# A change to a kernel

A Trainium2 kernel in raw Bass. Each change is traced through the code before it is run; then its result is given, and at the end why.

## The inputs

From the reference program:

~~~python
kernel_name = 'mk_gnn_ffn_d1_gnn_r32_2986a3'
~~~

The reference program's inputs, by name, type and shape:

~~~text
x: float32 [10000, 768]
src: int32 [10000]
dst: int32 [10000]
L0_gnn_W1: float32 [768, 2048]
L0_gnn_a1_src: float32 [4, 512]
L0_gnn_a1_dst: float32 [4, 512]
L0_gnn_b1: float32 [2048]
L0_gnn_W2: float32 [2048, 768]
L0_gnn_a2_src: float32 [1, 768]
L0_gnn_a2_dst: float32 [1, 768]
L0_gnn_b2: float32 [768]
L0_ffn_w_fc: float32 [96, 768]
L0_ffn_b_fc: float32 [96]
L0_ffn_w_proj: float32 [768, 96]
L0_ffn_b_proj: float32 [768]
L0_ffn_alpha_e: float32 [3]
L0_ffn_alpha_r: float32 [3]
~~~

## The kernel

This version passes the check below. Parts that the changes do not touch are left out, as marked.

~~~python
from contextlib import ExitStack
import numpy as np
import concourse.bass as bass
from concourse import mybir
ALU = mybir.AluOpType
ACT = mybir.ActivationFunctionType
AX = mybir.AxisListType
F32 = mybir.dt.float32
F32R = mybir.dt.float32r
F16 = mybir.dt.float16
I32 = mybir.dt.int32
N = 10000
# ... lines 13 to 26 left out
WPS = SN // WN
# ... lines 28 to 48 left out
    def link(self, ins):
        self.put(ins)
        self.wait()
class Mem:
# ... lines 53 to 58 left out
    def sb(self, name, shape, dt=F32):
        return self.ctx.enter_context(self.nc.sbuf_tensor(f"{self.tag}_{name}", shape, dt))
    def ps(self, name, shape, dt=F32):
        return self.ctx.enter_context(self.nc.psum_tensor(f"{self.tag}_{name}", shape, dt))
    def sem(self, name):
        self.sems.append(self.nc.alloc_semaphore(f"{self.tag}_{name}"))
        return self.sems[-1]
def row_parts(rows):
    cut = rows // 16 * 16
# ... lines 68 to 78 left out
def stage_constants(nc, c):
    with ExitStack() as ctx:
# ... lines 81 to 84 left out
        def _(pool):
# ... lines 86 to 94 left out
def stage_normalise(nc, c, io, dr):
    with ExitStack() as ctx:
# ... lines 97 to 136 left out
        def _(sp):
            def hold(sem, value):
                sp.wait_ge(sem, value)
                sp.sem_inc(held, 1)
# ... lines 141 to 143 left out
            def store_logits(s, b):
                hold(logit_ready, s + 1)
                for lo, hi in row_parts(TN):
                    sp.dma_start(l_rows[s, lo:hi], logit[lo:hi, b].rearrange("p t k -> p (t k)")).then_inc(logits_out[b], 16)
            def step(s, b, j):
                hold(hi_ready, NT * s + NT)
                hold(lo_ready, len(VECTOR_LOWS) * (s + 1))
                hold(pool_lo_ready, len(POOL_LOWS) * (s + 1))
                for lo, hi in row_parts(TN):
                    sp.dma_start(t_rows[s, lo:hi], parts[lo:hi, b].rearrange("p t k d -> p (t k d)")).then_inc(stored[b], 16)
                if within(s + NB):
                    hold(turned, NT * s + NT)
# ... lines 156 to 173 left out
        def _(pool):
# ... lines 175 to 189 left out
        def _(dve):
            PER = 2 * NT + NT + 4
            def statistics(u, b, j):
                q = Chain(dve, chain, PER * u)
                dve.wait_ge(xin[b], 32 * (j + 1))
                for t in range(NT):
                    for half in range(2):
                        q.put(nc.vector.bn_stats(stats[:, t, half], xb[:, b, t, half * (D // 2):(half + 1) * (D // 2)]))
# ... lines 198 to 240 left out
            for k in range(DC):
                dve.wait_ge(weights, 16 * (DC + 2))
                for side, a in ((0, asrc), (1, adst)):
                    for h in range(HEADS):
                        cols = slice(h * HID, h * HID + HID)
# ... lines 246 to 256 left out
        def _(act):
# ... lines 258 to 278 left out
        def _(pe):
# ... lines 280 to 317 left out
class Weights:
# ... lines 319 to 329 left out
        self.edges, self.before = m.sb("edges", [EP, NW // 8, EC]), m.sb("before", [EP, NW])
# ... lines 331 to 353 left out
    def parts(self, which):
# ... lines 355 to 359 left out
        for i in range(self.PIECES):
            at = slice(i * step, i * step + step)
            yield i, hi[:, at], lo[:, at], self.raw[:, at]
    def scalar(self, act):
        for which in range(2):
            act.wait_ge(self.scale_ready, which + 1)
            for _, hi, _, raw in self.parts(which):
# ... lines 367 to 400 left out
        ch.link(nc.vector.tensor_tensor_scan(out=self.row[:, 1:NW + 1], data0=self.zero[:], data1=self.count[:], initial=0.0,
                                             op0=ALU.add, op1=ALU.add))
# ... lines 403 to 451 left out
def stage_softmax(nc, c, io, table, rec, heads, extra=None, tag="sm"):
    H = heads
    with ExitStack() as ctx:
# ... lines 455 to 479 left out
        def _(sp):
# ... lines 481 to 498 left out
        def _(pool):
# ... lines 500 to 502 left out
            for idx, out, sem in ((src, gsrc, got_src), (dst, gdst, got_dst)):
                for k in range(EC):
                    nc.gpsimd.indirect_dma_start(out[:, k, :], None, table[:, :], bass.IndirectOffsetOnAxis(
                        ap=idx[:, k:k + 1], axis=0), bounds_check=N - 1, oob_is_err=False).then_inc(sem, 16)
        @block.vector
        def _(dve):
# ... lines 509 to 535 left out
            def scan(out, gate, x, op0, op1, neutral, backward):
# ... lines 537 to 553 left out
                at = slice(1, EP + 1)
# ... lines 555 to 587 left out
        def _(act):
# ... lines 589 to 594 left out
        def _(pe):
# ... lines 596 to 608 left out
    at = 2 * (k - MASKS_CHUNK)
# ... lines 610 to 619 left out
    before = lambda w: table_value(eng, c, CHUNKS + w, MAX_CHUNKS)
    return before(first + count) > before(first)
def windows_with_extras(eng, c, first, count, chunk, any_of_them=None):
    before = lambda w: table_value(eng, c, CHUNKS + w, MAX_CHUNKS)
# ... lines 624 to 629 left out
def load_extra_slots(nc, sp, c, rec, slots, sem, w, k):
    start = table_value(sp, c, w, E) + (k - table_value(sp, c, CHUNKS + w, MAX_CHUNKS)) * XE + WE
    start = nc.s_assert_within(start, 0, E, skip_runtime_bounds_check_because="a chunk starts at an edge of its window")
    for half in range(2):
        sp.dma_start(slots[XE * half:XE * half + XE, :], rec[bass.ds(start, XE), :]).then_inc(sem, 16)
def extra_slot_math(nc, ch, slots, rel, far, off, idx, idx_ready, w, heads):
    edges, nodes = slice(0, XE), slice(XE, 2 * XE)
    ch.link(nc.vector.tensor_tensor(rel[:], slots[:, 9:10], off, ALU.add))
    ch.link(nc.vector.tensor_scalar(far[:], rel[:], float(WN), FAR, ALU.is_ge, ALU.mult))
    nc.vector.tensor_tensor(idx[edges, :], slots[edges, 10:11], far[edges, :], ALU.add).then_inc(idx_ready, 1)
    nc.vector.tensor_tensor(idx[nodes, :], slots[nodes, 9:10], far[nodes, :], ALU.add).then_inc(idx_ready, 1)
    ch.put(nc.vector.tensor_copy(w[edges, :], slots[edges, 0:heads]))
    ch.link(nc.vector.tensor_scalar(w[nodes, :], slots[nodes, 4:4 + heads], slots[nodes, 8:9], None, ALU.subtract))
def stage_layers(nc, c, io, dr):
    with ExitStack() as ctx:
# ... lines 645 to 649 left out
        rel, far, own = m.sb("rel", [128, WPS]), m.sb("far", [128, WPS]), m.sb("own", [128, WPS])
# ... lines 651 to 655 left out
        idx = m.sb("idx", [128, WPS], I32)
# ... lines 657 to 667 left out
        look = m.ps("look", [128, WPS, 5])
        (init, posed, slots_in, idx_ready, mask_ready, looked, a_ready, z_done, zh_ready, zl_ready, p1_done, ex_ready,
         y_ready, g_ready, gh_ready, gl_ready, tile_done, h2a, h2b, chain, setup, held, paused,
         xslots_free, xslots_in, xidx_ready, xgathered, xa_ready, xz_done, xz_added, xchain) = (m.sem(n) for n in (
             "init", "posed", "slots_in", "idx_ready", "mask_ready", "looked", "a_ready", "z_done", "zh_ready", "zl_ready",
# ... lines 673 to 675 left out
        gathered = [m.sem(f"gathered{b}") for b in range(2)]
# ... lines 677 to 681 left out
        def _(sp):
# ... lines 683 to 715 left out
        def _(pool):
            nc.gpsimd.iota(posi[:], pattern=[[1, 128]], base=-WE, channel_multiplier=0).then_inc(posed, 1)
            nc.gpsimd.iota(idx[:, 0:1], pattern=[[0, 1]], base=-WE, channel_multiplier=1).then_inc(posed, 1)
            def hold(sem, value):
                pool.wait_ge(sem, value)
                pool.sem_inc(held, 1)
            pool.wait_ge(posed, 2)
            def gather(q, first):
                hold(idx_ready, q + 1)
                for i in range(WPS):
                    if not (first and i < 2):
                        hold(z_done, 3 * (WPS * q + i - 1))
                    nc.gpsimd.indirect_dma_start(rows[:, i % 2, :], None, dr.parts[:, :], bass.IndirectOffsetOnAxis(
                        ap=idx[:, i:i + 1], axis=0), bounds_check=N - 1, oob_is_err=False).then_inc(gathered[i % 2], 16)
            def extra_chunk(i, w, k):
                hold(xidx_ready, 2 * k + 2)
# ... lines 732 to 739 left out
        def _(dve):
# ... lines 741 to 747 left out
            ch.link(nc.vector.tensor_copy(place[:], idx[:, 0:1]))
# ... lines 749 to 763 left out
            def slot_math(qc, q, first):
                dve.wait_ge(slots_in, 16 * WPS * (q + 1))
                if not first:
                    for b in range(2):
                        dve.wait_ge(gathered[b], 16 * (WPS // 2) * q)
                qc.put(nc.vector.tensor_tensor(rel[:], slots[:, :, 9], woff[:], ALU.add))
                qc.link(nc.vector.tensor_tensor(own[:], slots[:, :, 10], wself[:], ALU.add))
                qc.put(nc.vector.tensor_scalar(woff[:], woff[:], step_off[:, 0:1], None, ALU.add))
                qc.put(nc.vector.tensor_scalar(wself[:], wself[:], step_self[:, 0:1], None, ALU.add))
                qc.put(nc.vector.tensor_scalar(xoff[:], xoff[:], float(-SN), None, ALU.add))
                qc.link(nc.vector.tensor_scalar(far[:], rel[:], float(WN), FAR, ALU.is_ge, ALU.mult))
                nc.vector.tensor_tensor(idx[:], own[:], far[:], ALU.add).then_inc(idx_ready, 1)
            def window_mask(q, i, first):
                if not (first and i < 2):
                    dve.wait_ge(looked, WPS * q + i - 1)
                nc.vector.tensor_scalar(mask[:, i % 2], pos[:], rel[:, i:i + 1], None, ALU.is_equal).then_inc(mask_ready, 1)
            def weights(qc, q):
                dve.wait_ge(looked, WPS * (q + 1))
                qc.link(nc.vector.tensor_tensor(w[:], slots[:, :, 0:HEADS], look[:, :, 4:5].broadcast_to([128, WPS, HEADS]),
                                                ALU.subtract))
                qc.link(nc.vector.tensor_tensor(w[:], w[:], look[:, :, 0:HEADS], ALU.add))
                qc.link(nc.vector.tensor_scalar(wh[:], w[:], SA, None, ALU.mult))
                qc.link(nc.vector.scalar_tensor_tensor(out=wl[:], in0=w[:], scalar=SA, in1=wh[:], op0=ALU.mult,
                                                       op1=ALU.subtract))
            def spread(qc, q, i, first):
                if not (first and i < 2):
                    dve.wait_ge(z_done, 3 * (WPS * q + i - 1))
                qc.link(nc.vector.tensor_scalar(near[:, i % 2], pos[:, WE:], rel[:, i:i + 1], None, ALU.is_equal))
# ... lines 792 to 836 left out
            def body(s, first, last):
                q = s + 1
                gc = Chain(dve, chain, KC * s)
                qc = Chain(dve, setup, q * per + ch.n)
                for k in range(KC):
# ... lines 842 to 846 left out
                    if k == ROWS_CHUNK:
                        slot_math(qc, q, False)
                    if k == ROWS_CHUNK + 1:
                        qc.wait()
                    for i in masks_beside(k):
                        window_mask(q, i, False)
                    if k == WEIGHTS_CHUNK:
                        weights(qc, q)
                    if k in (WEIGHTS_CHUNK + 1, WEIGHTS_CHUNK + 2):
                        spread(qc, q, k - WEIGHTS_CHUNK - 1, False)
                elu_low(s, KC - 1)
                extras = None if last else has_extras(dve, c, WPS * q, WPS)
                for what, n in second_phase():
                    if what == "window" and not last:
                        low_parts(q, n)
                        if n + 2 < WPS:
                            spread(qc, q, n + 2, False)
# ... lines 864 to 872 left out
                assert last or qc.n == per, qc.n
            qc = Chain(dve, setup, ch.n)
            slot_math(qc, 0, True)
            qc.wait()
            for i in range(WPS):
                window_mask(0, i, True)
            weights(qc, 0)
            spread(qc, 0, 0, True)
            spread(qc, 0, 1, True)
            for i in range(WPS):
                low_parts(0, i)
                if i + 2 < WPS:
                    spread(qc, 0, i + 2, True)
            assert qc.n == per, qc.n
# ... lines 887 to 892 left out
        def _(act):
# ... lines 894 to 930 left out
        def _(pe):
            pe.wait_ge(init, 2)
            def look_up(q, i):
                pe.wait_ge(mask_ready, WPS * q + i + 1)
                pe.matmul(look[:, i], mask[:, i % 2], slots[:, i, 4:9], start=True, stop=True).then_inc(looked, 1)
# ... lines 936 to 942 left out
            def window(q, i, first):
                pe.wait_ge(gathered[i % 2], 16 * (WPS // 2) * q + 16 * (i // 2 + 1))
# ... lines 945 to 958 left out
            def body(s, first, last):
                q = s + 1
                pe.wait_ge(zl_ready, 3 * WPS * (s + 1))
                for k in range(KC):
# ... lines 963 to 968 left out
                    for d in range(DC):
                        cols = slice(128 * k, 128 * k + 128)
# ... lines 971 to 979 left out
                for g in range(STEPS):
# ... lines 981 to 992 left out
                    nodes = slice(TN * t, TN * t + 128)
# ... lines 994 to 1011 left out
            with pe.Fori(1, NS - 1) as s:
                body(s, False, False)
            body(NS - 1, False, True)
def stage_extra_rows(nc, c, io, dr):
    with ExitStack() as ctx:
        m = Mem(nc, ctx, "more")
        slots, rows, acc = m.sb("slots", [128, REC]), m.sb("rows", [128, D]), m.sb("acc", [WN, D])
        rel, far, idx, w_ = m.sb("rel", [128, 1]), m.sb("far", [128, 1]), m.sb("idx", [128, 1], I32), m.sb("w", [128, 1])
        offi, off = m.sb("offi", [128, NW], I32), m.sb("off", [128, NW])
        posi, pos, att = m.sb("posi", [128, 128], I32), m.sb("pos", [128, 128]), m.sb("att", [128, 128])
        pa, pb = m.ps("pa", [128, 512]), m.ps("pb", [128, D - 512])
        (posed, copied, slots_free, slots_in, acc_in, idx_ready, gathered, att_ready, summed, added, stored, chain,
         held) = (m.sem(n) for n in ("posed", "copied", "slots_free", "slots_in", "acc_in", "idx_ready", "gathered",
                                     "att_ready", "summed", "added", "stored", "chain", "held"))
        block = ctx.enter_context(nc.Block())
        COPIES = 4
        any_chunk = lambda eng: eng.If(table_value(eng, c, CHUNKS + NW, MAX_CHUNKS) > 0)
        @block.sync
        def _(sp):
            def chunk(i, w, k):
                sp.wait_ge(slots_free, k + 1)
                sp.sem_inc(held, 1)
                load_extra_slots(nc, sp, c, dr.rec2, slots, slots_in, w, k)
                part = bass.ds(WN * w, WN)
                sp.dma_start(acc[:], dr.x_more[part, :]).then_inc(acc_in, 16)
                sp.wait_ge(added, k + 1)
                sp.sem_inc(held, 1)
                sp.dma_start(dr.x_more[part, :], acc[:]).then_inc(stored, 16)
                sp.wait_ge(stored, 16 * k + 16)
                sp.sem_inc(held, 1)
            with any_chunk(sp):
                for n in range(COPIES):
                    part = slice(n * (N // COPIES), (n + 1) * (N // COPIES))
                    sp.dma_start(dr.x_more[part, :], io["x"][part, :]).then_inc(copied, 16)
                sp.wait_ge(copied, 16 * COPIES)
                windows_with_extras(sp, c, 0, NW, chunk)
        @block.gpsimd
        def _(pool):
            def chunk(i, w, k):
                pool.wait_ge(idx_ready, 2 * k + 2)
                pool.sem_inc(held, 1)
                nc.gpsimd.indirect_dma_start(rows[:, :], None, dr.h2[:, :], bass.IndirectOffsetOnAxis(ap=idx[:, 0:1], axis=0),
                                             bounds_check=N - 1, oob_is_err=False).then_inc(gathered, 16)
            with any_chunk(pool):
                nc.gpsimd.iota(posi[:], pattern=[[1, 128]], base=0, channel_multiplier=0).then_inc(posed, 1)
                nc.gpsimd.iota(offi[:], pattern=[[-WN, NW]], base=0, channel_multiplier=0).then_inc(posed, 1)
                windows_with_extras(pool, c, 0, NW, chunk)
        @block.vector
        def _(dve):
            def chunk(i, w, k):
                ch = Chain(dve, chain, 4 * k + 4)
                dve.wait_ge(slots_in, 32 * k + 32)
                extra_slot_math(nc, ch, slots, rel, far, off[:, bass.ds(w, 1)], idx, idx_ready, w_, 1)
                nc.vector.memset(far[:], 0.0).then_inc(slots_free, 1)
                nc.vector.tensor_scalar(att[:], pos[:], rel[:, 0:1], w_[:, 0:1], ALU.is_equal, ALU.mult).then_inc(att_ready, 1)
                dve.wait_ge(summed, k + 1)
                dve.wait_ge(acc_in, 16 * k + 16)
                nc.vector.tensor_tensor(acc[:, 0:512], acc[:, 0:512], pa[0:WN, :], ALU.add)
                nc.vector.tensor_tensor(acc[:, 512:D], acc[:, 512:D], pb[0:WN, :], ALU.add).then_inc(added, 1)
                assert ch.n == 4, ch.n
            with any_chunk(dve):
                ch = Chain(dve, chain)
                ch.put(nc.vector.memset(rows[:], 0.0))
                dve.wait_ge(posed, 2)
                ch.put(nc.vector.tensor_copy(pos[:], posi[:]))
                ch.put(nc.vector.tensor_copy(off[:], offi[:]))
                ch.link(nc.vector.memset(far[:], 0.0))
                nc.vector.memset(rel[:], 0.0).then_inc(slots_free, 1)
                windows_with_extras(dve, c, 0, NW, chunk)
        @block.tensor
        def _(pe):
            def chunk(i, w, k):
                pe.wait_ge(att_ready, k + 1)
                pe.wait_ge(gathered, 16 * k + 16)
                pe.matmul(pa[:], att[:], rows[:, 0:512], start=True, stop=True)
                pe.matmul(pb[:], att[:], rows[:, 512:D], start=True, stop=True).then_inc(summed, 1)
                pe.wait_ge(added, k + 1)
            with any_chunk(pe):
                windows_with_extras(pe, c, 0, NW, chunk)
OT = 2 * WN
# ... lines 1092 to 1100 stand in the diff
EMBEDS = (384, 576, D)
PARTS = (slice(0, EMBEDS[0]), slice(EMBEDS[0], EMBEDS[1]), slice(EMBEDS[1], EMBEDS[2]))
assert F <= 2 * EMBEDS[0]
def stage_output(nc, c, io, dr):
    with ExitStack() as ctx:
        m = Mem(nc, ctx, "out")
        wfc, wpr = m.sb("wfc", [F, D]), m.sb("wpr", [128, DC, F])
        w0, w1 = m.sb("w0", [128, DC, F]), m.sb("w1", [F + 1, D])
        b0, b2 = m.sb("b0", [F, 1]), m.sb("b2", [OT, D])
        bp = m.sb("bp", [1, D])
        ae, ar, pairs, coef = m.sb("ae", [128, 3]), m.sb("ar", [128, 3]), m.sb("pairs", [128, 3]), m.sb("coef", [128, 3])
        x = m.sb("x", [OT, GT, D])
        xn = m.sb("xn", [OT, 2, D])
        xt = m.sb("xt", [128, 2, DC, OT])
        rows = m.sb("rows", [128, RB, D])
        slots = m.sb("slots", [128, GW, REC])
        names = ("rel", "far", "own", "woff", "wself", "w", "rel_now", "w_now")
        rel, far, own, woff, wself, w, rel_now, w_now = (m.sb(n, [128, GW]) for n in names)
        idx, idx_now = m.sb("idx", [128, GW], I32), m.sb("idx_now", [128, GW], I32)
        is_edge, is_self, step_off, step_self, place = (m.sb(n, [128, 1]) for n in ("is_edge", "is_self", "step_off",
                                                                                   "step_self", "place"))
        posi = m.sb("posi", [128, 128], I32)
        pos, pos_own = m.sb("pos", [128, 128]), m.sb("pos_own", [128, 128])
        mask = m.sb("mask", [128, MB, 128])
        att = m.sb("att", [128, RB, 128])
        stats, mv = m.sb("stats", [OT, 2, 2, 6]), m.sb("mv", [OT, 2, 2])
        ve, rough, sq, rstd = (m.sb(n, [OT, 2]) for n in ("ve", "rough", "sq", "rstd"))
        power, spare = m.sb("power", [OT, 1]), m.sb("spare", [1, 1])
        u, u2, th = (m.sb(n, [F, 2, OT]) for n in ("u", "u2", "th"))
        g = m.sb("g", [F + 1, 2, OT])
        pa = [m.ps(f"pa{i}", [128, 512]) for i in range(2)]
        pa_tail = m.ps("pa_tail", [128, D - 512])
        pt = [m.ps(f"pt{i}", [128, 4, 128]) for i in range(2)]
        po = [m.ps(f"po{i}", [128, 512]) for i in range(2)]
        ph = m.ps("ph", [128, 512])
        look = ph[:, 0:2 * GW].rearrange("p (i k) -> p i k", k=2)
        hid = ph[0:F, 128:128 + OT]
        sems = ("par_in", "coef_ready", "turned_w", "w_ready", "init", "posed", "slots_in", "idx_ready", "mask_ready",
                "looked", "weights_ready", "att_ready", "agg_done", "x2_ready", "ve_ready", "pow_ready", "xn_ready",
                "turned", "xt_ready", "h_done", "u_ready", "t_ready", "th_ready", "g_ready", "o_done", "o_ready",
                "xb_ready", "tail_read", "chain", "setup", "gelu", "prep", "bias_in",
                "held", "paused")
        (par_in, coef_ready, turned_w, w_ready, init, posed, slots_in, idx_ready, mask_ready, looked, weights_ready,
         att_ready, agg_done, x2_ready, ve_ready, pow_ready, xn_ready, turned, xt_ready, h_done, u_ready, t_ready,
         th_ready, g_ready, o_done, o_ready, xb_ready, tail_read, chain, setup, gelu, prep, bias_in, held, paused) = (m.sem(n) for n in sems)
        gathered = [m.sem(f"gathered{b}") for b in range(RB)]
        x_in = [m.sem(f"x_in{j}") for j in range(GT)]
# ... lines 1148 to 1154 stand in the diff
            with eng.Fori(1, NG - 2) as grp:
                for j in range(GT):
                    iteration(grp, j)
            for t in range((NG - 2) * GT, LAST + 1):
                iteration(t // GT, t % GT)
        def tile_at(grp, j, ahead):
            at = j + ahead
            there, t = grp + at // GT, GT * grp + at
            return t, at % GT, there, (0 <= t < TILES if isinstance(t, int) else True)
        def beyond(t, n):
# ... lines 1165 to 1171 stand in the diff
        def _(sp):
            row = lambda name: io[name].rearrange("(a d) -> a d", a=1)
            sp.dma_start(ae[:], row("alpha_e").broadcast_to([128, 3])).then_inc(par_in, 16)
            sp.dma_start(ar[:], row("alpha_r").broadcast_to([128, 3])).then_inc(par_in, 16)
            sp.dma_start(wfc[:], io["w_fc"]).then_inc(par_in, 16)
            sp.dma_start(wpr[:], io["w_proj"].rearrange("(k p) f -> p k f", p=128)).then_inc(par_in, 16)
            sp.dma_start(b0[:], io["b_fc"].rearrange("(p a) -> p a", a=1)).then_inc(par_in, 16)
            sp.dma_start(bp[:], row("b_proj")).then_inc(par_in, 16)
            sp.dma_start(b2[:], row("b2").broadcast_to([OT, D])).then_inc(par_in, 16)
            def load_slots(grp):
                for i in range(GW):
                    start = sp.value_load(c.table[0:1, bass.ds(GW * grp + i, 1)], min_val=0, max_val=E)
                    sp.dma_start(slots[0:WE, i, :], dr.rec2[bass.ds(start, WE), :]).then_inc(slots_in, 16)
            chunks = table_value(sp, c, CHUNKS + NW, MAX_CHUNKS)
            def load_rows(t, at, source, wait):
                if wait is not None:
                    sp.wait_ge(x_out[at], wait)
                    sp.sem_inc(paused, 1)
                for lo, hi in row_parts(OT):
                    sp.dma_start(x[lo:hi, at], source[bass.ds(OT * t + lo, hi - lo), :]).then_inc(x_in[at], 16)
            def load_x(t, at, wait=None):
                with sp.If(chunks > 0):
                    load_rows(t, at, dr.x_more, wait)
# ... lines 1195 to 1201 stand in the diff
                    sp.wait_ge(weights_ready, grp + 2)
                    load_slots(grp + 2)
                t, at, there, ok = tile_at(grp, j, -4)
                if ok:
                    sp.wait_ge(o_ready, t + 1)
                    for lo, hi in row_parts(OT):
# ... lines 1208 to 1214 stand in the diff
            schedule(sp, iteration)
            for j in range(GT):
                sp.wait_ge(x_out[j], 32 * NG)
        @block.gpsimd
        def _(pool):
            def hold(sem, value):
                pool.wait_ge(sem, value)
                pool.sem_inc(held, 1)
            nc.gpsimd.iota(posi[:], pattern=[[1, 128]], base=0, channel_multiplier=0).then_inc(posed, 1)
            nc.gpsimd.iota(idx[:, 0:1], pattern=[[0, 1]], base=-WE, channel_multiplier=1).then_inc(posed, 1)
            nc.gpsimd.memset(power[:], -0.5).then_inc(posed, 1)
            pool.wait_ge(posed, 3)
            pool.wait_ge(par_in, 16 * 7)
            pool.wait_ge(init, 3)
            def iteration(grp, j):
                t, at, there, ok = tile_at(grp, j, 1)
# ... lines 1231 to 1242 stand in the diff
                            bounds_check=N - 1, oob_is_err=False).then_inc(gathered[i % RB], 16)
                t, at, there, ok = tile_at(grp, j, 0)
                if ok:
                    pool.wait_ge(ve_ready, t + 1)
                    nc.gpsimd.tensor_tensor(rough[:, at % 2:at % 2 + 1], ve[:, at % 2:at % 2 + 1], power[:], ALU.pow)\
                        .then_inc(pow_ready, 1)
            schedule(pool, iteration)
        @block.vector
        def _(dve):
            ch = Chain(dve, setup)
            nc.vector.memset(rows[:], 0.0).then_inc(init, 1)
            ch.put(nc.vector.memset(att[:], 0.0))
            ch.put(nc.vector.memset(w1[:], 0.0))
            ch.put(nc.vector.memset(g[:], 1.0))
            dve.wait_ge(init, 1)
            dve.wait_ge(posed, 2)
            ch.put(nc.vector.tensor_copy(pos[:], posi[:]))
            ch.put(nc.vector.tensor_scalar(pos_own[:], posi[:], float(-WE), None, ALU.add))
            ch.put(nc.vector.memset(slots[:], 0.0))
            ch.link(nc.vector.tensor_copy(place[:], idx[:, 0:1]))
            ch.put(nc.vector.tensor_scalar(is_self[:], place[:], 0.0, None, ALU.is_ge))
            ch.link(nc.vector.tensor_scalar(is_edge[:], place[:], 0.0, None, ALU.is_lt))
            ch.put(nc.vector.tensor_scalar(step_off[:], is_edge[:], float(-WN * GW), None, ALU.mult))
            ch.put(nc.vector.tensor_scalar(step_self[:], is_self[:], float(WN * GW), None, ALU.mult))
            for i in range(GW):
                ch.put(nc.vector.tensor_scalar(woff[:, i:i + 1], is_edge[:], float(-WN * i), None, ALU.mult))
                ch.put(nc.vector.tensor_scalar(wself[:, i:i + 1], place[:], float(WN * i), is_self[:, 0:1], ALU.add, ALU.mult))
                ch.put(nc.vector.tensor_copy(slots[:, i, 0:1], is_self[:]))
                ch.put(nc.vector.tensor_scalar(slots[:, i, 9:10], place[:], 0.0, None, ALU.max))
            ch.wait()
            nc.vector.memset(mask[:], 0.0).then_inc(init, 1)
            nc.vector.memset(far[:], 0.0).then_inc(init, 1)
            dve.wait_ge(par_in, 16 * 7)
            ch.link(nc.vector.tensor_scalar(pairs[:], ae[:], ar[:, 0:1], None, ALU.mult))
            for n in (1, 2):
                ch.link(nc.vector.scalar_tensor_tensor(out=pairs[:], in0=ae[:], scalar=ar[:, n:n + 1], in1=pairs[:],
                                                       op0=ALU.mult, op1=ALU.add))
            ch.link(nc.vector.tensor_copy(coef[:, 2:3], pairs[:, 2:3]))
            for n in (1, 0):
                ch.link(nc.vector.tensor_tensor(coef[:, n:n + 1], pairs[:, n:n + 1], coef[:, n + 1:n + 2], ALU.add))
            for n, part in enumerate(PARTS):
                ch.put(nc.vector.tensor_scalar(wfc[:, part], wfc[:, part], coef[0:F, n:n + 1], None, ALU.mult))
                ch.put(nc.vector.tensor_scalar(bp[:, part], bp[:, part], coef[0:1, n:n + 1], None, ALU.mult))
            ch.put(nc.vector.tensor_scalar(b0[:], b0[:], coef[0:F, 0:1], None, ALU.mult))
            ch.wait()
            nc.vector.memset(th[:], 0.0).then_inc(w_ready, 1)
            nc.vector.memset(u2[:], 0.0).then_inc(w_ready, 1)
            dve.wait_ge(turned_w, 1)
            for k in range(2):
                ch.put(nc.vector.tensor_copy(w0[:, 3 * k:3 * k + 3], pt[k][:, 0:3, 0:F]))
            ch.put(nc.vector.tensor_copy(w1[0:F, 0:512], po[0][0:F, :]))
            ch.link(nc.vector.tensor_copy(w1[0:F, 512:D], po[1][0:F, 0:D - 512]))
            for n, part in enumerate(PARTS):
                ch.put(nc.vector.tensor_scalar(w1[0:F, part], w1[0:F, part], coef[0:F, n:n + 1], 0.5, ALU.mult, ALU.mult))
            ch.wait()
            nc.vector.memset(stats[:], 0.0).then_inc(w_ready, 1)
            def slot_math(grp):
                qc = Chain(dve, prep, PREP * grp)
                dve.wait_ge(slots_in, 16 * GW * (grp + 1))
                qc.put(nc.vector.tensor_tensor(rel[:], slots[:, :, 9], woff[:], ALU.add))
                qc.link(nc.vector.tensor_tensor(own[:], slots[:, :, 10], wself[:], ALU.add))
                qc.put(nc.vector.tensor_scalar(woff[:], woff[:], step_off[:, 0:1], None, ALU.add))
                qc.put(nc.vector.tensor_scalar(wself[:], wself[:], step_self[:, 0:1], None, ALU.add))
                qc.link(nc.vector.tensor_scalar(far[:], rel[:], float(WN), FAR, ALU.is_ge, ALU.mult))
                qc.link(nc.vector.tensor_tensor(idx[:], own[:], far[:], ALU.add))
            def window_mask(grp, i):
                if i >= MB:
                    dve.wait_ge(looked, GW * grp + i - MB + 1)
                elif not isinstance(grp, int) or grp:
                    dve.wait_ge(looked, GW * grp)
                nc.vector.tensor_scalar(mask[:, i % MB], pos_own[:], rel[:, i:i + 1], None, ALU.is_equal).then_inc(mask_ready, 1)
            def weights(grp):
# ... lines 1315 to 1330 stand in the diff
                                            ALU.is_equal, ALU.mult).then_inc(att_ready, 1)
            def iteration(grp, j):
                t, at, _, ok = tile_at(grp, j, 0)
                b = at % 2
                col = slice(b, b + 1)
                lc = Chain(dve, chain, 7 * t)
                if ok:
                    dve.wait_ge(agg_done, t + 1)
                    dve.wait_ge(xb_ready, t + 1)
                    nc.vector.tensor_tensor(x[:, at, 512:D], x[:, at, 512:D], pa_tail[0:OT, :], ALU.add)\
                        .then_inc(tail_read, 1)
                    nc.vector.tensor_tensor(x[:, at, 0:512], x[:, at, 0:512], pa[b][0:OT, :], ALU.add)\
                        .then_inc(x2_ready, 1)
                    dve.wait_ge(x2_ready, t + 1)
                    for half in range(2):
                        lc.put(nc.vector.bn_stats(stats[:, b, half], x[:, at, half * (D // 2):(half + 1) * (D // 2)]))
                    lc.wait()
                    nc.vector.memset(spare[:], 0.0)
                    lc.link(nc.vector.bn_aggr(mv[:, b], stats[:, b].rearrange("p a b -> p (a b)")))
                    nc.vector.tensor_scalar(ve[:, col], mv[:, b, 1:2], EPS, None, ALU.add).then_inc(ve_ready, 1)
                if next_group(grp):
                    if j == ROWS_AT:
# ... lines 1353 to 1363 stand in the diff
                    dve.wait_ge(u_ready, 2 * (tg + 1))
                    gc = Chain(dve, gelu, tg)
                    gc.link(nc.vector.tensor_scalar(u2[:, gb], u2[:, gb], 0.044715, 1.0, ALU.mult, ALU.add))
                    nc.vector.tensor_tensor(u2[:, gb], u2[:, gb], u[:, gb], ALU.mult).then_inc(t_ready, 1)
                tf, af, _, okf = tile_at(grp, j, -4)
                if okf:
                    dve.wait_ge(o_done, tf + 1)
                    nc.vector.tensor_tensor(x[:, af, 0:512], x[:, af, 0:512], po[0][0:OT, :], ALU.add)
                    nc.vector.tensor_tensor(x[:, af, 512:D], x[:, af, 512:D], po[1][0:OT, 0:D - 512], ALU.add)\
                        .then_inc(o_ready, 1)
                if okg:
                    dve.wait_ge(th_ready, tg + 1)
                    nc.vector.scalar_tensor_tensor(out=g[0:F, gb], in0=th[:, gb], scalar=1.0, in1=u[:, gb], op0=ALU.add,
                                                   op1=ALU.mult).then_inc(g_ready, 1)
                if ok:
                    dve.wait_ge(pow_ready, t + 1)
                    lc.link(nc.vector.tensor_tensor(sq[:, col], rough[:, col], rough[:, col], ALU.mult))
                    lc.link(nc.vector.tensor_tensor(sq[:, col], sq[:, col], ve[:, col], ALU.mult))
                    lc.link(nc.vector.tensor_scalar(sq[:, col], sq[:, col], -0.5, 1.5, ALU.mult, ALU.add))
                    lc.link(nc.vector.tensor_tensor(rstd[:, col], rough[:, col], sq[:, col], ALU.mult))
                    if beyond(t, 2):
                        dve.wait_ge(turned, t - 1)
                    nc.vector.tensor_scalar(xn[:, b], x[:, at], mv[:, b, 0:1], rstd[:, col], ALU.subtract, ALU.mult)\
                        .then_inc(xn_ready, 1)
                    assert lc.n == 7, lc.n
            slot_math(0)
# ... lines 1390 to 1395 stand in the diff
            act.wait_ge(w_ready, 2)
            def iteration(grp, j):
                tg, ag, _, okg = tile_at(grp, j, -3)
                if okg:
                    act.wait_ge(t_ready, tg + 1)
                    nc.scalar.activation(th[:, ag % 2], u2[:, ag % 2], ACT.Tanh, scale=GELU_C).then_inc(th_ready, 1)
                t, at, _, ok = tile_at(grp, j, -1)
                if ok:
                    act.wait_ge(turned, t + 1)
                    if beyond(t, 2):
                        act.wait_ge(h_done, t - 1)
                    for k in range(2):
                        nc.scalar.activation(xt[:, at % 2, 3 * k:3 * k + 3], pt[k][:, 0:3, 0:OT], ACT.Copy)\
                            .then_inc(xt_ready, 1)
                th_, ah_, _, okh = tile_at(grp, j, -2)
                if okh:
                    act.wait_ge(h_done, th_ + 1)
                    if beyond(th_, 2):
                        act.wait_ge(g_ready, th_ - 1)
                    hb = ah_ % 2
                    nc.scalar.activation(u[:, hb], hid, ACT.Identity, bias=b0[:]).then_inc(u_ready, 1)
                    nc.scalar.activation(u2[:, hb], hid, ACT.Square, bias=b0[:]).then_inc(u_ready, 1)
            schedule(act, iteration)
        @block.tensor
        def _(pe):
            pe.wait_ge(w_ready, 2)
            for k in range(DC):
                pe.transpose(pt[k // 3][:, k % 3, 0:F], wfc[:, 128 * k:128 * k + 128], c.ident[0:F, 0:F])
            for k in range(DC):
                ins = pe.transpose(po[k // 4][0:F, 128 * (k % 4):128 * (k % 4) + 128], wpr[:, k], c.ident[:])
            ins.then_inc(turned_w, 1)
            def look_up(grp, i):
                pe.wait_ge(mask_ready, GW * grp + i + 1)
                pe.matmul(look[:, i], mask[:, i % MB], slots[:, i, 4:9:4], start=True, stop=True).then_inc(looked, 1)
            for i in range(GW):
                look_up(0, i)
            pe.wait_ge(w_ready, 3)
            pe.wait_ge(bias_in, 16)
            def iteration(grp, j):
                t, at, there, ok = tile_at(grp, j, 1)
                if ok:
                    pe.wait_ge(att_ready, 2 * (t + 1))
                    if beyond(t, 2):
                        pe.wait_ge(x2_ready, t - 1)
                    for i in (2 * at, 2 * at + 1):
                        pe.wait_ge(gathered[i % RB], 16 * (GW // RB) * there + 16 * (i // RB + 1))
                        go = dict(start=(i % 2 == 0), stop=(i % 2 == 1))
                        pe.matmul(pa[at % 2][:], att[:, i % RB], rows[:, i % RB, 0:512], **go)
                    if beyond(t, 1):
                        pe.wait_ge(tail_read, t)
                    for i in (2 * at, 2 * at + 1):
                        ins = pe.matmul(pa_tail[:], att[:, i % RB], rows[:, i % RB, 512:D], start=(i % 2 == 0),
                                        stop=(i % 2 == 1))
                    ins.then_inc(agg_done, 1)
                t, at, _, ok = tile_at(grp, j, -1)
                if ok:
                    pe.wait_ge(xn_ready, t + 1)
                    if beyond(t, 1):
                        pe.wait_ge(xt_ready, 2 * t)
                    for k in range(DC):
                        ins = pe.transpose(pt[k // 3][:, k % 3, 0:OT], xn[:, at % 2, 128 * k:128 * k + 128],
                                           c.ident[0:OT, 0:OT])
                    ins.then_inc(turned, 1)
                if next_group(grp) and j == WEIGHTS_AT:
                    pe.wait_ge(weights_ready, grp + 2)
                t, at, _, ok = tile_at(grp, j, -2)
                if ok:
                    pe.wait_ge(xt_ready, 2 * (t + 1))
                    if beyond(t, 1):
                        pe.wait_ge(u_ready, 2 * t)
                    for k in range(DC):
                        ins = pe.matmul(hid, w0[:, k], xt[:, at % 2, k], start=(k == 0), stop=(k == DC - 1))
                    ins.then_inc(h_done, 1)
                t, at, _, ok = tile_at(grp, j, -3)
                if ok:
                    pe.wait_ge(g_ready, t + 1)
                    if beyond(t, 1):
                        pe.wait_ge(o_ready, t)
                    pe.matmul(po[0][0:OT, :], g[:, at % 2], w1[:, 0:512], start=True, stop=True)
                    pe.matmul(po[1][0:OT, 0:D - 512], g[:, at % 2], w1[:, 512:D], start=True, stop=True).then_inc(o_done, 1)
                if next_group(grp) and looks(j):
# ... lines 1477 to 1514 left out
~~~

## The check

Each version is built for the chip and then run in the instruction-level simulator with its race detector on. The run must end, and the outputs must be finite and agree with the reference within bounds. A version can fail by a data race, a semaphore race, a deadlock, NaN or inf, wrong values, a read of memory that it has not written, or a refusal by the build. The simulator fills memory that was never written with NaN and refuses most reads of bytes that still belong to an earlier tile.

## Change 1, to the kernel above

~~~diff
--- before.py
+++ after.py
@@ -1092,9 +1092,11 @@
 GT = 10
 GW = 2 * GT
 NG = N // (OT * GT)
-RB = 4
-LOOKS = 5
-ROWS_AT, LOOKS_AT, WEIGHTS_AT = 2, 3, 7
+RB = 10
+AHEAD = 3
+X_AHEAD = 4
+LOOKS = 7
+ROWS_AT, LOOKS_AT, WEIGHTS_AT, REST_AT = 2, 3, 6, 9
 MB = 2 * LOOKS
 PREP = 8
 GELU_C = float(np.sqrt(2.0 / np.pi))
@@ -1148,7 +1150,7 @@
         x_out = [m.sem(f"x_out{j}") for j in range(GT)]
         block = ctx.enter_context(nc.Block())
         TILES = NG * GT
-        FIRST, LAST = -2, TILES + 3
+        FIRST, LAST = -AHEAD, TILES + 3
         def schedule(eng, iteration):
             for t in range(FIRST, GT):
                 iteration(t // GT, t % GT)
@@ -1165,7 +1167,7 @@
             return t >= n if isinstance(t, int) else True
         def looks(j):
             at = LOOKS * (j - LOOKS_AT)
-            return range(at, at + LOOKS) if 0 <= at < GW else range(0)
+            return range(at, min(at + LOOKS, GW)) if 0 <= at < GW else range(0)
         def next_group(grp):
             return 0 <= grp < NG - 1 if isinstance(grp, int) else True
         @block.sync
@@ -1195,7 +1197,7 @@
                 with sp.Else():
                     load_rows(t, at, io["x"], wait)
             def iteration(grp, j):
-                t, at, there, ok = tile_at(grp, j, 4)
+                t, at, there, ok = tile_at(grp, j, X_AHEAD)
                 if ok:
                     load_x(t, at, 32 * there if beyond(t, GT) else None)
                 if j == WEIGHTS_AT + 1 and not (isinstance(grp, int) and grp + 2 >= NG):
@@ -1208,7 +1210,7 @@
                         sp.dma_start(dr.out[bass.ds(OT * t + lo, hi - lo), :], x[lo:hi, at]).then_inc(x_out[at], 16)
             sp.wait_ge(init, 3)
             load_slots(0)
-            for at in range(2):
+            for at in range(X_AHEAD - AHEAD):
                 load_x(at, at)
             sp.wait_ge(w_ready, 2)
             sp.dma_start(w1[F:F + 1, :], bp[:]).then_inc(bias_in, 16)
@@ -1231,12 +1233,12 @@
                 if ok:
                     pool.wait_ge(x_in[at], 32 * (there + 1))
                     nc.gpsimd.tensor_tensor(x[:, at], x[:, at], b2[:], ALU.add).then_inc(xb_ready, 1)
-                t, at, there, ok = tile_at(grp, j, 2)
+                t, at, there, ok = tile_at(grp, j, AHEAD)
                 if ok:
-                    if at == 0:
-                        hold(idx_ready, there + 1)
-                    if beyond(t, 2):
-                        hold(agg_done, t - 1)
+                    if at % (RB // 2) == 0:
+                        hold(idx_ready, 2 * there + 1 + at // (RB // 2))
+                    if beyond(t, RB // 2):
+                        hold(agg_done, t + 1 - RB // 2)
                     for i in (2 * at, 2 * at + 1):
                         nc.gpsimd.indirect_dma_start(
                             rows[:, i % RB, :], None, dr.h2[:, :], bass.IndirectOffsetOnAxis(ap=idx_now[:, i:i + 1], axis=0),
@@ -1315,16 +1317,18 @@
                 qc = Chain(dve, prep, PREP * grp + 6)
                 dve.wait_ge(looked, GW * (grp + 1))
                 qc.link(nc.vector.tensor_tensor(w[:], slots[:, :, 0], look[:, :, 1], ALU.subtract))
+                nc.vector.tensor_tensor(w_now[:], w[:], look[:, :, 0], ALU.add).then_inc(weights_ready, 1)
+                qc.link(nc.vector.tensor_copy(rel_now[:], rel[:]))
+                rows_now(grp, 0)
+            def rows_now(grp, half):
                 if not isinstance(grp, int) or grp:
                     for b in range(RB):
-                        dve.wait_ge(gathered[b], 16 * (GW // RB) * grp)
-                nc.vector.tensor_tensor(w_now[:], w[:], look[:, :, 0], ALU.add).then_inc(weights_ready, 1)
-                qc.link(nc.vector.tensor_copy(rel_now[:], rel[:]))
-                dve.wait_ge(weights_ready, grp + 1)
-                nc.vector.tensor_copy(idx_now[:], idx[:]).then_inc(idx_ready, 1)
+                        dve.wait_ge(gathered[b], 16 * (2 * (grp - 1) + half + 1))
+                at = slice(RB * half, RB * half + RB)
+                nc.vector.tensor_copy(idx_now[:, at], idx[:, at]).then_inc(idx_ready, 1)
             def spread(t, at):
-                if beyond(t, 2):
-                    dve.wait_ge(agg_done, t - 1)
+                if beyond(t, RB // 2):
+                    dve.wait_ge(agg_done, t + 1 - RB // 2)
                 for i in (2 * at, 2 * at + 1):
                     half = slice(WN * (i % 2), WN * (i % 2) + WN)
                     nc.vector.tensor_scalar(att[:, i % RB, half], pos[:, 0:WN], rel_now[:, i:i + 1], w_now[:, i:i + 1],
@@ -1353,11 +1357,13 @@
                         slot_math(grp + 1)
                     for i in looks(j):
                         window_mask(grp + 1, i)
-                t2, at2, _, ok2 = tile_at(grp, j, 2)
+                t2, at2, _, ok2 = tile_at(grp, j, AHEAD)
                 if ok2:
                     spread(t2, at2)
                 if next_group(grp) and j == WEIGHTS_AT:
                     weights(grp + 1)
+                if next_group(grp) and j == REST_AT:
+                    rows_now(grp + 1, 1)
                 tg, ag, _, okg = tile_at(grp, j, -3)
                 gb = ag % 2
                 if okg:
@@ -1390,6 +1396,7 @@
             for i in range(GW):
                 window_mask(0, i)
             weights(0)
+            rows_now(0, 1)
             schedule(dve, iteration)
         @block.scalar
         def _(act):
~~~

### Trace

1. Hunks in order.
 - Constants: RB 4 to 10 (`rows`, `att`, the `gathered` list), LOOKS 5 to 7 (so MB 10 to 14, `mask`), WEIGHTS_AT 7 to 6; new AHEAD=3, X_AHEAD=4, REST_AT=9.
 - FIRST becomes -3.
 - `looks` is clipped at GW.
 - SP uses X_AHEAD, and its prologue loads `range(1)`.
 - Pool gathers at AHEAD, waits on `idx_ready` twice per group, and waits on `agg_done` at distance 5.
 - `weights` loses its `gathered` waits and `dve.wait_ge(weights_ready, grp + 1)`; `rows_now` copies half of `idx_now`; `spread` waits at distance 5.
 - DVE `iteration` adds `rows_now(grp + 1, 1)` at j=9, and the prologue adds `rows_now(0, 1)`.

2. Ring of ten slots. Tile `at` uses i = 2at, 2at+1 and slot i % 10, so tile t reuses the slots of tile t-5. Pool holds `agg_done >= t - 4`, which is the completion of tile t-5. For t=5 the value is 1; for t=23 it is 19. `agg_done` is incremented by the last tail matmul, after both `pa` matmuls, and matmuls complete in program order, so `rows` and `att` are free. `spread` waits on the same value. Parity: 10 is even, so slot i % 10 always gets the column half `WN * (i % 2)`, and the other half keeps the zero of `memset(att[:], 0.0)`. All ten slots of `rows` are zeroed by the full memset, so out-of-bounds gathers leave finite data.

3. Gather counts. Each slot gets GW // RB = 2 gathers per group. PE waits for `16 * 2 * there + 16 * (i // 10 + 1)`: group 3, i=13 gives 96+32=128, the eighth gather on slot 3. Can two DMAs on one semaphore be in flight, so that partial counts mix? The second is issued only after `agg_done` of the tile whose matmuls waited for the first in full. The counts stay exact multiples when used.

4. `idx_now` reuse. Group g half 0 writes columns 0..9, last read by the gathers of group g-1, tiles 0..4. The wait is 16*(2(g-1)+1): for g=1 it is 16 and for g=5 it is 144, on all ten slots, which is the first gather of group g-1 in each slot. Half 1 writes columns 10..19 and waits for 32g, all of group g-1. Gathers of tiles 5..9 may still run during the half 0 copy, but they read the other columns. The slices are disjoint, so no conflict.

5. Pool's matching waits. For at=0 the hold is `2 * there + 1`, for at=5 it is `2 * there + 2`. `idx_ready` rises once per half: group 0 gives 1 and 2, group 1 gives 3 and 4. Tiles 1..4 and 6..9 follow on the same queue. Correct numbers, integer or loop expression alike.

6. Source of half 1. `idx` for group g+1 is written at j=2 of group g and copied at j=6 and j=9. The next write is j=2 of group g+1, after several chain waits on the same engine. In the prologue both copies precede `schedule`. The copy at j=9 reads the intended group.

7. Removed wait on `weights_ready`. It ensured that `w_now` had landed before `spread` used it as a pointer scalar, and the Trainium skill warns that such a same-engine read can be stale without a semaphore or an intervening operation. Does anything replace it? After `w_now` comes `qc.link(nc.vector.tensor_copy(rel_now[:], rel[:]))`, which `put`s and waits on a later DVE instruction. VectorE's queue is strict FIFO by the Trainium skill. Whether one instruction's completion covers its predecessor here is shown by a printed use: `x[:, at, 512:D]` increments only `tail_read`, and then `dve.wait_ge(x2_ready, t + 1)` alone precedes a bn_stats of columns 384..767. Besides the wait, the `rel_now` and `idx_now` copies stand between the write and the first `spread`. The linked copy closes the question.

8. Moved `weights` against old readers. At j=6 `spread` handles tile 9 of the group, then `weights(grp+1)` overwrites `w_now` and `rel_now`; at j=7 `spread` takes tile 0 of the next group. AHEAD=3 and WEIGHTS_AT=6 agree. Chain count: six in `slot_math`, two links in `weights`, PREP=8; `rows_now` adds none.

9. Looks. j=3 gives 0..6, j=4 gives 7..13, j=5 gives 14..19, j=6 has at=21 and is empty: 20 in all, finished before `weights` at j=6. Mask slot i % 14: i=14 waits for looked 20g+1, i=19 for 20g+6, the previous owners; i<14 waits for the whole previous group. DVE at j=5 waits on PE lookups of j=3, whose predecessors need DVE work of j=3 at the latest. No cycle.

10. Bank `ph`. `look` and `hid` share it. PE at j == WEIGHTS_AT waits `weights_ready, grp + 2` before writing `hid`, so the DVE reads of `look` at j=6 are over; the increment is on `w_now`, the last reader of `look`. PE's lookups against ACT's reads of `hid` depend on lines after `if next_group(grp) and looks(j):`, which are left out; the lookup rows move only by using j=3..5 instead of 3..6.

11. SP prologue. The prologue loads tile 0; iteration (-1,7) loads tile 1, (-1,8) tile 2, (-1,9) tile 3, (0,0) tile 4. No tile is missed or doubled. `load_slots(1)` needs j=7 with grp=-1: FIRST=-3 starts exactly at (-1,7), where `weights_ready >= 1` comes from `weights(0)` ahead of DVE's schedule. The `slots` overwrite therefore follows every lookup and both reads in `weights`.

12. Deadlock over engines. Pool at iteration t holds `agg_done` for tile t-2, produced by PE iteration t-3, which needs `xn_ready` of tile t-4, whose pow Pool issued four iterations back. DVE at j=9 waits on gathers up to tile 9, issued in Pool iteration j=6 before its pow; that Pool iteration needs at most DVE's `ve_ready` of tile 5. DVE at j=6 waits on gathers issued by Pool j=1. Last group: `next_group(9)` is false, and Pool (9,6) gathers tile 99 with `idx_ready` 20 already given at DVE (8,9). All terminate.

13. Space and semaphores. Growth per partition is 6*768*4 = 18432 for `rows`, 3072 for `att`, 2048 for `mask`: 23552 bytes. The stage's large tiles (x 30720, rows 30720, mask 7168, xn 6144, att 5120, xt about 4800, several of 3072) sum to about 105 KB, far below about 208 KiB. Semaphores grow by 6 to 55 in this stage; how earlier ones are released is left out. PSUM stays at 8 tiles. Operands of the sliced int32 copy are plain SBUF accesses.

14. Weighing. No printed line yields a fault. The riskiest access is `spread`'s read of `w_now` after the dropped wait, closed by the linked `rel_now` copy; next is the half overwrite of `idx_now`, closed by `16 * (2 * (grp - 1) + half + 1)`. The remaining doubt lies in the hidden lookup lines and semaphore release. The forecast is a pass.

Verdict before the run: it passes the check (chance of passing: 87 in 100).

### Result

The version passed the check.

## Why change 1 passed

A near version failed with a data race:

~~~text
RaceCondition: Single-core race (core 0)
WRITE(out_x) without proper synchronization with prior op WRITE(out_x) that updates out_x_in1 to 16, but this WRITE only waited on out_x_in1 >= 0. Both are SDMA packets (numbered per (queue, engine) ring, over the whole run, in the order their producers registered them): prior is packets on HWDGE queue of SP (qSPDynamicHW) engines 0,1,2,3,4,5,6,7,8,9,10,11,12,13,14,15 (#720 on engine 0); current is packets on HWDGE queue of SP (qSPDynamicHW) engines 0,1,2,3,4,5,6,7,8,9,10,11,12,13,14,15 (#723 on engine 0): same ring (engine 0), but no packet from #720 up to (not including) #723 carries DMB or  [cut]
[cut]
~~~

From that version to this one:

~~~diff
--- before.py
+++ after.py
@@ -1095,4 +1095,5 @@
 RB = 10
 AHEAD = 3
+X_AHEAD = 4
 LOOKS = 7
 ROWS_AT, LOOKS_AT, WEIGHTS_AT, REST_AT = 2, 3, 6, 9
@@ -1197,5 +1198,5 @@
                     load_rows(t, at, io["x"], wait)
             def iteration(grp, j):
-                t, at, there, ok = tile_at(grp, j, 4)
+                t, at, there, ok = tile_at(grp, j, X_AHEAD)
                 if ok:
                     load_x(t, at, 32 * there if beyond(t, GT) else None)
@@ -1210,5 +1211,5 @@
             sp.wait_ge(init, 3)
             load_slots(0)
-            for at in range(2):
+            for at in range(X_AHEAD - AHEAD):
                 load_x(at, at)
             sp.wait_ge(w_ready, 2)
~~~

The tightest place is the hand-over from SP's prologue to its schedule. `FIRST, LAST = -AHEAD, TILES + 3` now starts at t = -3, that is (-1, 7), and `tile_at(grp, j, X_AHEAD)` with 4 loads tile 1 there. `for at in range(X_AHEAD - AHEAD):` is `range(1)`, so the prologue loads tile 0 alone and each tile is loaded once.

The near version had `range(2)` with the same lead of 4. Tile 1 was then loaded in the prologue and again at (-1, 7), where `beyond(t, GT)` is false for t = 1 and `wait` is None. The message fits: both WRITEs to `out_x` are on SP's queue, the prior one brings `out_x_in1` to 16, and the current one waited on >= 0. Before the change, FIRST = -2 made the first scheduled load tile 2, which matched `range(2)`.

The rule comes from the message, and the Trainium skill agrees: two DMAs on one queue are not ordered, so a second write of the same bytes needs a wait that shows the first one complete.

The larger ring of `rows` holds by `hold(agg_done, t + 1 - RB // 2)`, that of `att` by the same count in `spread`, that of `mask` by the `looked` waits in `window_mask`, and the halves of `idx_now` by `16 * (2 * (grp - 1) + half + 1)`.

On a chip. No chip run of this version is shown, and a pass in the simulator leaves that open.

The trace in hindsight. Step 11 decided it: it ran SP's first trips and found no tile missed or doubled. Its "both reads in `weights`" is false for `slots`: `weights` reads `slots` once, in the linked subtraction into `w`, and the `weights_ready` increment comes after that, so the conclusion stands.

Step 12 is false in "which needs `xn_ready` of tile t-4": PE's iteration t-3 makes that wait after the `agg_done` increment, so the last one before it is tile t-5. The link to tile t-4's pow runs through `tail_read` instead, and still closes.

Step 13 is false in "grow by 6 to 55": 35 names plus 10 `gathered`, 10 `x_in` and 10 `x_out` make 65, up from 59.

Step 12's "tile 99" and "`idx_ready` 20" assume ten groups; WN is left out. Step 10 left PE's hidden lookups open, and step 13 semaphore release; the pass settles both for the checker.

To carry over. When a pipeline's start index moves, recompute for each lead distance which item the first scheduled trip handles, and check that the prologue stops just before it, so that no buffer is loaded twice without a wait.
